# A change to a kernel

A Trainium2 kernel in raw Bass. Each change is traced through the code before it is run; then its result is given, and at the end why.

## The inputs

From the reference program:

~~~python
kernel_name = 'mk_decoder_preln_d2_seqx_r4_c4dda0'
~~~

The reference program's inputs, by name, type and shape:

~~~text
x: float32 [16, 100, 256]
ctx_1024: float32 [16, 361, 256]
mask_BxS2_ik1: int32 [16, 361]
L0_attn_ln1_g: float32 [256]
L0_attn_ln1_b: float32 [256]
L0_attn_Wq: float32 [256, 1024]
L0_attn_bq: float32 [1024]
L0_attn_Wk: float32 [256, 1024]
L0_attn_bk: float32 [1024]
L0_attn_Wv: float32 [256, 1024]
L0_attn_bv: float32 [1024]
L0_attn_Wg: float32 [256, 1024]
L0_attn_bg: float32 [1024]
L0_attn_decay_logit: float32 [16]
L0_attn_Wo: float32 [1024, 256]
L0_attn_bo: float32 [256]
L0_attn_ln2_g: float32 [256]
L0_attn_ln2_b: float32 [256]
L0_attn_W1: float32 [256, 1024]
L0_attn_b1: float32 [1024]
L0_attn_W2: float32 [1024, 256]
L0_attn_b2: float32 [256]
L0_xattn_Wq: float32 [256, 16, 64]
L0_xattn_bq: float32 [16, 64]
L0_xattn_Wk: float32 [256, 16, 64]
L0_xattn_bk: float32 [16, 64]
L0_xattn_Wv: float32 [256, 16, 64]
L0_xattn_bv: float32 [16, 64]
L0_xattn_Wo: float32 [16, 64, 256]
L0_xattn_bo: float32 [256]
L0_ffn_weight: float32 [256, 256]
L0_ffn_bias: float32 [256]
L0_ffn_delta_w: float32 [256, 8]
L0_ffn_delta_act: float32 [1]
L1_attn_W_attn: float32 [768, 256]
L1_attn_b_attn: float32 [768]
L1_attn_W_proj: float32 [256, 256]
L1_attn_b_proj: float32 [256]
L1_attn_rel_emb: float32 [32, 16]
L1_xattn_Wq: float32 [256, 256]
L1_xattn_Wk: float32 [256, 256]
L1_xattn_Wv: float32 [256, 256]
L1_ffn_w_gate: float32 [768, 256]
L1_ffn_w_up: float32 [768, 256]
L1_ffn_w_down: float32 [256, 768]
~~~

## The kernel

This version passes the check below. Parts that the changes do not touch are left out, as marked.

~~~python
from contextlib import ExitStack, contextmanager
import numpy as np
import concourse.bass as bass
from concourse import mybir
ALU = mybir.AluOpType
ACT = mybir.ActivationFunctionType
F32 = mybir.dt.float32
I32 = mybir.dt.int32
F32R = mybir.dt.float32r
AX_X = mybir.AxisListType.X
AXES_XY = mybir.AxisListType.XY
ds = bass.ds
B, T, D = 16, 100, 256
S = 361
P = 128
KD = D // P
H, DH = 16, 64
C = H * DH
KC = C // P
DH1 = D // H
G = 4
NG = B // G
N = G * T
I1 = 768
KI = I1 // P
BLOCK = 32
KS = [(k * P, min(P, S - k * P)) for k in range((S + P - 1) // P)]
NS = len(KS)
SP = S + S % 2
PI = 16
EPS = 1e-5
ROUND = 12582912.0
EXPONENT = 0x7F800000
BUCKETS, MAX_DISTANCE = 32, 128
LINE = 2 * T - 1
MASKED = -1e30
MASK_FILL = -99999.0
VECTORS = [("L0_attn_ln1_g", 2), ("L0_attn_ln1_b", 2), ("L0_attn_bq", 8), ("L0_attn_bk", 8), ("L0_attn_bv", 8),
# ... lines 39 to 44 left out
NV = _n
def vec_col(vec, name, c):
    return vec[:, COL[name] + c:COL[name] + c + 1]
class Chain:
    def __init__(self, engine, sem):
        self.engine, self.sem, self.base, self.n = engine, sem, 0, 0
    def link(self, instruction):
        instruction.then_inc(self.sem, 1)
        self.n += 1
        self.engine.wait_ge(self.sem, self.base + self.n)
    @contextmanager
    def rounds(self, i, count, per, first=0):
        before = self.base + self.n
        self.base, self.n = i * per + (before - first * per), 0
        yield
        assert self.n == per, f"a round links {self.n} ops, not {per}"
        self.base, self.n = before + count * per, 0
def decoder_kernel(nc, a, out):
    with ExitStack() as ctx:
        def sem(name):
            return ctx.enter_context(nc.semaphore(name))
        def sb(name, shape, dt=F32, scope=ctx):
            return scope.enter_context(nc.sbuf_tensor(name, shape, dt))
        bank = [ctx.enter_context(nc.psum_tensor(f"bank{k}", [P, 512], F32)) for k in range(8)]
        ident = sb("ident", [P, P])
# ... lines 70 to 82 left out
        wv1 = sb("wv1", [P, KD, D])
        wproj = sb("wproj", [P, KD, D])
        bq1 = sb("bq1", [P, 4])
        bk1 = sb("bk1", [P, 4])
# ... lines 87 to 174 left out
            relb = sb("relb", [T, 4, 4, T], scope=s)
            bproj = sb("bproj", [T, D], scope=s)
            bv1 = sb("bv1", [T, D], scope=s)
            mirror = sb("mirror", [T, T], scope=s)
            zTb = sb("zTb", [P, KD, 2 * T], scope=s)
            q1T = sb("q1T", [P, 4, 2 * T], scope=s)
            k1T = sb("k1T", [P, 4, 2 * T], scope=s)
            v1 = sb("v1", [T, 2, H, DH1 + 1], scope=s)
            s1 = sb("s1", [T, 2, H, T], scope=s)
            p1T = sb("p1T", [T, 2, H, T], scope=s)
            mx1 = sb("mx1", [T, 2, H], scope=s)
            rs1 = sb("rs1", [T, 2, H], scope=s)
            y1 = sb("y1", [T, 2, D], scope=s)
            y1T = sb("y1T", [P, 2, KD, T], scope=s)
# ... lines 189 to 207 left out
        scratch = nc.dram_tensor("line_scratch", [H, LINE], F32, kind="Internal").ap()
# ... lines 209 to 224 left out
        xa_s, xa_max, xa_exp, xa_p = sem("xa_s"), sem("xa_max"), sem("xa_exp"), sem("xa_p")
        xa_t, xa_pT, xa_av, xa_o, xa_wo, xa_x = sem("xa_t"), sem("xa_pT"), sem("xa_av"), sem("xa_o"), sem("xa_wo"), sem("xa_x")
        ff_q, ff_t, ff_c, ff_mm, ff_x = sem("ff_q"), sem("ff_t"), sem("ff_c"), sem("ff_mm"), sem("ff_x")
        a1_zb, a1_qkv, a1_sb, a1_s, a1_sub = sem("a1_zb"), sem("a1_qkv"), sem("a1_sb"), sem("a1_s"), sem("a1_sub")
        a1_exp, a1_t, a1_ca, a1_cd, a1_av = sem("a1_exp"), sem("a1_t"), sem("a1_ca"), sem("a1_cd"), sem("a1_av")
        a1_v = sem("a1_v")
        a1_y, a1_yt, a1_yc, a1_pr, a1_x, a1_ones = sem("a1_y"), sem("a1_yt"), sem("a1_yc"), sem("a1_pr"), sem("a1_x"), sem("a1_ones")
        xc_in = [sem(f"xc_in{r}") for r in range(G)]
        x1_mask = sem("x1_mask")
# ... lines 234 to 243 left out
        VEC_DMAS = len(VECTORS) + 1
        BIAS_DMAS = 4 + 8
        RAW_DMAS = 9 + 2
        prep_all = {"transposes": 0}
        def quads():
            jobs = []
            for k in range(KD):
                jobs.append([(raw_attn[:, m, k * P:(k + 1) * P], None) for m in range(4)] + [("qk", k, 0)])
            jobs.append([(raw_attn[:, 4 + m, k * P:(k + 1) * P], None) for k in range(KD) for m in range(2)] + [("v", wv1, 0)])
            jobs.append([(raw_proj[:, m, k * P:(k + 1) * P], None) for k in range(KD) for m in range(2)] + [("v", wproj, 0)])
            jobs.append([(raw_v[:, m, k * P:(k + 1) * P], None) for k in range(KD) for m in range(2)] + [("v", wvx, 0)])
            for need, raw, dst in ((1, raw_up, wup), (2, raw_gate, wgate)):
                for k in range(KD):
                    jobs.append([(raw[:, m, k * P:(k + 1) * P], None) for m in range(4)] + [("cols", dst[:, k, 0:4 * P], need)])
                jobs.append([(raw[:, 4 + m, k * P:(k + 1) * P], None) for k in range(KD) for m in range(2)] + [("tail", dst, need)])
            for i in range(3):
                jobs.append([(raw_down[:, m, (2 * i + j) * P:(2 * i + j + 1) * P], None) for j in range(2) for m in range(2)]
                            + [("down", i, 3)])
            jobs.append([(raw_ffn[:, m, k * P:(k + 1) * P], None) for k in range(KD) for m in range(2)] + [("ffn", wffn, 4)])
            return jobs
        JOBS = quads()
        SB = [[5, 6, 7, 0], [1, 2, 3, 4]]
        TURN = {1: 3 * NG + 1, 2: 4 * NG + 2, 3: 4 * NG + 3, 4: 4 * NG + 4}
        HEAD = range(H)
        TAIL = {0: H - 3, 1: H - 2, 3: H - 1}
        def item_bank(n):
            return bank[(n + 1) % 3 if n < 8 else n - 5 if n < 10 else (n - 10) % 3]
        def copied(n, odd):
            return n + 1 if n < 10 else 10 + (n - 10) // 2 + (1 if (n - 10) % 2 >= odd else 0)
        COPIED = 13
        def pair(c, e):
            return slice(e * DH, (e + 1) * DH), 2 * c + e
        @block.sync
        def _(sp):
            sp.dma_start(x[:], a["x"].rearrange("b t d -> t b d")).then_inc(x_in, 16)
            sp.dma_start(ident[:], a["identity"]).then_inc(consts_in, 16)
            sp.dma_start(onehot[:], a["bucket_onehot"]).then_inc(consts_in, 16)
            sp.dma_start(rel[0:BUCKETS, :], a["L1_attn_rel_emb"]).then_inc(consts_in, 16)
# ... lines 282 to 299 left out
            for k, dst in enumerate((bq1, bk1)):
                for j in range(4):
                    src = battn[k * D:(k + 1) * D].rearrange("(c j d) -> j d c", j=4, d=DH1)[j]
                    sp.dma_start(dst[32 * j:32 * j + DH1, :], src, allow_slow_non_contiguous=True).then_inc(bias_in, 16)
            sp.wait_ge(prep_line, 1)
            sp.dma_start(scratch, line[:]).then_inc(line_in, 16)
# ... lines 306 to 310 left out
            def load_ctx(b):
                src = a["ctx_1024"][b]
                for k, (k0, n) in enumerate(KS):
                    sp.dma_start(cx[0:n, k, :], src[..., k0:k0 + n, :] if len(src.shape) == 2 else src[:, k0:k0 + n, :]
                                 .rearrange("a s d -> s (a d)")).then_inc(cx_in, 16)
# ... lines 316 to 320 left out
            sp.wait_ge(ff_x, NG + 1)
            sp.dma_start(bproj[:], a["L1_attn_b_proj"].partition_broadcast(T)).then_inc(relb_in, 16)
            sp.dma_start(bv1[:], battn[2 * D:3 * D].partition_broadcast(T)).then_inc(relb_in, 16)
            sp.dma_start(mirror[:], a["mirror"]).then_inc(relb_in, 16)
            for j in range(4):
                src = bass.AP(tensor=scratch.tensor, offset=j * LINE, ap=[[1, T], [4 * LINE, 4], [1, T]])
                sp.dma_start(relb[:, j], src).then_inc(relb_in, 16)
            def load_1(b, r):
                src, m = a["ctx_1024"][b], a["mask_BxS2_ik1"][b]
                if len(src.shape) == 3:
                    src, m = src.rearrange("a s d -> (a s) d"), m.rearrange("a s -> (a s)")
                for k, (k0, n) in enumerate(KS):
                    sp.dma_start(xc[0:n, r, k, :], src[k0:k0 + n, :]).then_inc(xc_in[r], 16)
                sp.dma_start(mask_i[:, r, :], m.partition_broadcast(T)).then_inc(xc_in[r], 16)
# ... lines 335 to 374 left out
        def _(pe):
# ... lines 376 to 383 left out
            def transposes(banks, count):
                for k in range(KD):
                    for t in range(G):
                        mm = pe.transpose(bank[banks + k][:, t * T:(t + 1) * T], u[:, t, k * P:(k + 1) * P],
                                          ident[0:T, 0:T])
                    mm.then_inc(count, 1)
            def norm_transposes(n):
                with pe.Fori(0, NG) as g:
                    pe.wait_ge(ln_z[n], g + 1)
                    transposes(0, ln_t[n])
                    pe.wait_ge(ln_done[n], KD * g + KD)
            def all_transposes(n):
                for g in range(NG):
                    pe.wait_ge(ln_z[n], g + 1)
                    if g >= 2:
                        pe.wait_ge(ln_done[n], KD * (g - 1))
                    for k in range(KD):
                        for t in range(G):
                            mm = pe.transpose(bank[KD * (g % 2) + k][:, t * T:(t + 1) * T],
                                              z[:, G * g + t, k * P:(k + 1) * P], ident[0:T, 0:T])
                        mm.then_inc(ln_t[n], 1)
                pe.wait_ge(ln_done[n], KD * NG)
# ... lines 406 to 459 left out
            def split_matmul(o, wh, wl, mh, ml, start, stop):
                pe.matmul(o, wh, mh, start=start, stop=False)
                pe.matmul(o, wh, ml, start=False, stop=False)
                return pe.matmul(o, wl, mh, start=False, stop=stop)
            def context(k, o):
                for kt, (k0, r) in enumerate(KS):
                    mm = pe.transpose(o[:, k0:k0 + r], cx[0:r, kt, k * P:(k + 1) * P], ident[0:r, 0:r])
                mm.then_inc(xa_ct, 1)
            def transposed(b, j, first=False):
                pe.wait_ge(xa_p, H * b + j + 1)
                if j >= 2 or not first:
                    pe.wait_ge(xa_pT, H * b + j - 1)
                for kt, (k0, r) in enumerate(KS):
                    mm = pe.transpose(bank[3 + j % 2][0:r, kt * T:(kt + 1) * T], prob[:, j % 4, k0:k0 + r], ident[0:T, 0:T])
                mm.then_inc(xa_t, 1)
            def weighted(b, m, first=False):
                pe.wait_ge(xa_pT, H * b + 2 * m + 2)
                if m >= 2 or not first:
                    pe.wait_ge(xa_o, KC * b + m - 1)
                for kt, (k0, r) in enumerate(KS):
                    mm = pe.matmul(bank[5 + m % 2][:, 0:2 * T], vv[0:r, kt, m * P:(m + 1) * P], pT[0:r, m % 2, kt, :],
                                   start=(kt == 0), stop=(kt == NS - 1))
                mm.then_inc(xa_av, 1)
            def output_product(b, o=bank[7]):
                if b is not None:
                    pe.wait_ge(xa_oT, KC * b + KC)
                for m in range(KC):
                    mm = split_matmul(o[0:T, 0:D], oTh[:, m, :], oTl[:, m, :], wxoh[:, m, :], wxol[:, m, :], m == 0, m == KC - 1)
                mm.then_inc(xa_wo, 1)
            def batch(b, first, last):
                pe.wait_ge(xa_cl, KD * b + KD)
                for n in range(PI):
# ... lines 492 to 527 left out
                for h in HEAD:
# ... lines 529 to 536 left out
                    split_matmul(bank[h % 3][0:T, 0:SP], qzh[:, h, :], qzl[:, h, :], kTh[:, h // 2, :], kTl[:, h // 2, :],
                                 True, True).then_inc(xa_s, 1)
                    if h >= 3:
                        transposed(b, h - 3, first)
# ... lines 541 to 581 left out
            pe.wait_ge(relb_in, 112)
            pe.wait_ge(bias_in, 16 * BIAS_DMAS)
            pe.wait_ge(a1_ones, 1)
            with pe.Fori(0, B // 2) as i:
                for n, w in enumerate((wq1, wk1)):
                    for m in range(4):
                        for k in range(KD):
                            mm = pe.matmul(bank[2 * n + m // 2][:, (m % 2) * 2 * T:(m % 2 + 1) * 2 * T],
                                           w[:, k, m * P:(m + 1) * P], zT[:, k, ds(2 * T * i, 2 * T)],
                                           start=(k == 0), stop=(k == KD - 1))
                        if m % 2:
                            mm.then_inc(a1_qkv, 1)
                pe.wait_ge(a1_zb, i + 1)
                for p in range(2):
                    for k in range(KD):
                        mm = pe.matmul(bank[4][0:T, p * D:(p + 1) * D], zTb[:, k, p * T:(p + 1) * T], wv1[:, k, :],
                                       start=(k == 0), stop=(k == KD - 1))
                mm.then_inc(a1_qkv, 1)
                pe.wait_ge(a1_sb, 4 * i + 4)
                for p in range(2):
                    for j in range(4):
                        if p == 1 and j == 3:
                            pe.wait_ge(a1_v, i + 1)
                        for c in range(4):
                            dst = bank[SB[p][j]][0:T, c * T:(c + 1) * T]
                            pe.matmul(dst, mirror[:], relb[:, j, c, :], start=True, stop=False)
                            mm = pe.matmul(dst, q1T[32 * j:32 * j + 32, c, p * T:(p + 1) * T],
                                           k1T[32 * j:32 * j + 32, c, p * T:(p + 1) * T], start=False, stop=True)
                        mm.then_inc(a1_s, 1)
                for p in range(2):
                    for j in range(4):
                        pe.wait_ge(a1_exp, 8 * i + 4 * p + j + 1)
                        for c in range(4):
                            mm = pe.transpose(bank[SB[p][j]][0:T, c * T:(c + 1) * T], s1[:, p, 4 * j + c, :], ident[0:T, 0:T])
                        mm.then_inc(a1_t, 1)
                for p in range(2):
                    pe.wait_ge(a1_ca, 4 * i + 2 * p + 2)
                    pe.wait_ge(a1_cd, 4 * i + 2 * p + 2)
                    pe.wait_ge(a1_v, i + 1)
                    for j in range(4):
                        for c in range(4):
                            h = 4 * c + j
                            mm = pe.matmul(bank[5 + p][0:T, h * 17:(h + 1) * 17], p1T[:, p, 4 * j + c, :], v1[:, p, h, :],
                                           start=True, stop=True)
                    mm.then_inc(a1_av, 1)
                for p in range(2):
                    pe.wait_ge(a1_y, 2 * i + p + 1)
                    for k in range(KD):
                        mm = pe.transpose(bank[(7, 0)[p]][:, k * T:(k + 1) * T], y1[:, p, k * P:(k + 1) * P], ident[0:T, 0:T])
                    mm.then_inc(a1_yt, 1)
                for p in range(2):
                    pe.wait_ge(a1_yc, 2 * i + p + 1)
                    for k in range(KD):
                        mm = pe.matmul(bank[1 + p][0:T, 0:D], y1T[:, p, k, :], wproj[:, k, :], start=(k == 0), stop=(k == KD - 1))
                    mm.then_inc(a1_pr, 1)
                pe.wait_ge(a1_x, i + 1)
            all_transposes(3)
            with pe.Fori(0, NG) as g:
                for m in range(KD):
# ... lines 641 to 688 left out
            def spread(n):
                rows_n = T if n == 0 else P
                pe.wait_ge(f1_am, n + 1)
                pe.transpose(bank[7][0:1, 0:rows_n], amax[0:rows_n, 60:61], ident[0:rows_n, 0:rows_n]).then_inc(f1_amt, 1)
                pe.wait_ge(f1_sc, n + 1)
                pe.matmul(bank[7][:, 256:257], ones[0:1, :], sc[0:1, 30:31], start=True, stop=True).then_inc(f1_scb, 1)
            spread(0)
            norm_transposes(4)
# ... lines 697 to 717 left out
        def _(act):
            def deviation(turn):
                act.wait_ge(var_ready, turn)
                nc.scalar.activation(std, moments[:, :, 1], ACT.Sqrt, bias=eps[0:T, :]).then_inc(std_ready, 1)
            def column(name, c):
                return vec[:, COL[name] + c:COL[name] + c + 1]
            def norm_copies(n, first_turn, per):
                with act.Fori(0, NG) as g:
                    for r in range(per):
                        deviation(first_turn + per * g + r + 1)
                    for k in range(KD):
                        act.wait_ge(ln_t[n], KD * g + k + 1)
                        dst = zT[:, k, ds(N * g, N)]
                        if n == 0:
                            nc.scalar.activation(dst, bank[k][:, 0:N], ACT.Identity, scale=column("L0_attn_ln1_g", k),
                                                 bias=column("L0_attn_ln1_b", k)).then_inc(ln_done[n], 1)
                        else:
                            nc.scalar.copy(dst, bank[k][:, 0:N]).then_inc(ln_done[n], 1)
# ... lines 736 to 744 left out
            def all_copies(n, turn):
                act.wait_ge(var_ready, turn)
                nc.scalar.activation(std_all[:], moments_all[:, :, 1], ACT.Sqrt, bias=eps[0:T, :]).then_inc(std_ready, 1)
                for g in range(NG):
                    for k in range(KD):
                        act.wait_ge(ln_t[n], KD * g + k + 1)
                        nc.scalar.copy(zT[:, k, N * g:N * (g + 1)], bank[KD * (g % 2) + k][:, 0:N]).then_inc(ln_done[n], 1)
# ... lines 752 to 782 left out
            with act.Fori(0, NG) as g:
                for c in range(KC):
# ... lines 785 to 789 left out
                    nc.scalar.activation(gate0[:, p, :], bank[4 * p + 3][:, 0:N], ACT.Sigmoid,
                                         bias=column("L0_attn_bg", c)).then_inc(l0_g, 1)
                deviation(2 * NG + g + 1)
                for k in range(KD):
                    act.wait_ge(l0_t, KD * g + k + 1)
                    nc.scalar.activation(zT[:, k, ds(N * g, N)], bank[4 + k][:, 0:N], ACT.Identity,
                                         scale=column("L0_attn_ln2_g", k), bias=column("L0_attn_ln2_b", k)).then_inc(l0_h, 1)
                for c in range(KC):
                    act.wait_ge(l0_w1, KC * g + c + 1)
                    nc.scalar.activation(outs[:, c, :], bank[c % 4][:, 0:N], ACT.Gelu,
                                         bias=column("L0_attn_b1", c)).then_inc(l0_gelu, 1)
            all_copies(1, TURN[1])
            act.wait_ge(wx_in, 64)
# ... lines 803 to 806 left out
            act.wait_ge(xa_wl, 3)
            def probabilities(b, j, first=False):
                m = j // 2
                if j % 2 == 0 and (m >= 2 or not first):
                    act.wait_ge(xa_av, KC * b + m - 1)
                act.wait_ge(xa_t, H * b + j + 1)
                src = bank[3 + j % 2]
                half = slice((j % 2) * T, (j % 2 + 1) * T)
                nc.scalar.copy(pT[:, m % 2, 0:2, half], src[:, 0:2 * T].rearrange("p (k q) -> p k q", k=2))
                r = KS[2][1]
                nc.scalar.copy(pT[0:r, m % 2, 2, half], src[0:r, 2 * T:3 * T]).then_inc(xa_pT, 1)
            def heads_out(b, m, first=False):
                if m >= 2 or not first:
                    act.wait_ge(xa_oT, KC * b + m - 1)
                act.wait_ge(xa_av, KC * b + m + 1)
                nc.scalar.copy(pairs[:, m % 2, :], bank[5 + m % 2][:, 0:2 * T]).then_inc(xa_o, 1)
            def act_batch(b, first, last):
                if not first:
                    heads_out(b - 1, KC - 3)
                for n in range(PI):
# ... lines 827 to 829 left out
                    if n < 8:
                        nc.scalar.activation(kTh[:, n, :], o[:, 0:SP], ACT.Identity,
                                             bias=column("L0_xattn_bk", n)).then_inc(xa_act, 1)
                    elif n < 10:
                        for m in range(4):
# ... lines 835 to 880 left out
            act.wait_ge(bias_in, 16 * BIAS_DMAS)
            nc.scalar.mul(bq1[:], bq1[:], DH1 ** -0.5).then_inc(act_link, 1)
            act.wait_ge(act_link, 3)
            with act.Fori(0, B // 2) as i:
                nc.scalar.copy(zTb[:], zT[:, :, ds(2 * T * i, 2 * T)]).then_inc(a1_zb, 1)
                for p in range(2):
                    for j in range(4):
                        act.wait_ge(a1_sub, 8 * i + 4 * p + j + 1)
                        nc.scalar.activation(s1[:, p, 4 * j:4 * j + 4, :], s1[:, p, 4 * j:4 * j + 4, :],
                                             ACT.Exp).then_inc(a1_exp, 1)
                for p in range(2):
                    for j in range(2):
                        act.wait_ge(a1_t, 8 * i + 4 * p + j + 1)
                        nc.scalar.copy(p1T[:, p, 4 * j:4 * j + 4, :], bank[SB[p][j]][0:T, 0:4 * T]
                                       .rearrange("k (c q) -> k c q", c=4)).then_inc(a1_ca, 1)
                for p in range(2):
                    act.wait_ge(a1_yt, 2 * i + p + 1)
                    nc.scalar.copy(y1T[:, p], bank[(7, 0)[p]][:, 0:KD * T].rearrange("p (k q) -> p k q", k=KD))\
                        .then_inc(a1_yc, 1)
            all_copies(3, TURN[3])
            with act.Fori(0, NG) as g:
                for m in range(KD):
                    act.wait_ge(x1_q, KD * g + m + 1)
# ... lines 904 to 920 left out
            act.wait_ge(var_ready, TURN[4])
            nc.scalar.activation(std_all[:], moments_all[:, :, 1], ACT.Sqrt, bias=eps[0:T, :]).then_inc(std_ready, 1)
            with act.Fori(0, NG) as g:
                for k in range(KD):
# ... lines 925 to 931 left out
            def rounded(turn, g, col):
                part = gt[:, :, ds(N * g, N)]
                nc.scalar.activation(part, part, ACT.Identity, scale=sc[:, col:col + 1], bias=sc[:, 32:33]).then_inc(f1_r, 1)
            def sigmoid(g):
                act.wait_ge(f1_g, g + 1)
                act.wait_ge(f1_p, g + 1)
                nc.scalar.activation(tm[:, 0], gt[:, :, ds(N * g, N)], ACT.Sigmoid).then_inc(act_link, 1)
                act.wait_ge(act_link, g + 4)
                nc.scalar.activation(tm[:, 0], tm[:, 0], ACT.Identity, scale=65536.0, bias=sc[:, 32:33]).then_inc(f1_sig, 1)
            act.wait_ge(f1_ca, 2 * KI * NG)
            act.wait_ge(f1_k, 1)
# ... lines 943 to 952 left out
        def _(dve):
# ... lines 954 to 970 left out
            def all_rows(turn):
                for b in range(B):
                    ins = nc.vector.bn_stats(stats_all[:, b, :], x[:, b, :])
                link(ins)
                for b in range(B):
                    ins = nc.vector.bn_aggr(moments_all[:, b, :], stats_all[:, b, :])
                ins.then_inc(var_ready, 1)
                dve.wait_ge(std_ready, turn)
                link(nc.vector.reciprocal(rstd_all[:], std_all[:]))
            def all_normalized(group):
                for b in range(G * group, G * group + G):
                    ins = nc.vector.tensor_scalar(z[:, b, :], x[:, b, :], moments_all[:, b, 0:1], rstd_all[:, b:b + 1],
                                                  ALU.subtract, ALU.mult)
                return ins
            def row_of(tensor, g, t):
                return tensor[:, ds(G * g + t, 1), :].rearrange("p a d -> p (a d)")
            def norm(n):
                all_rows(TURN[n])
                for g in range(NG):
                    all_normalized(g).then_inc(ln_z[n], 1)
            def blocks(ap):
                return ap.rearrange("p (n e) -> p n e", e=BLOCK)
            def over(ap, n):
                return ap.unsqueeze(2).broadcast_to([ap.shape[0], n, BLOCK])
            def fp4(src, n, scale, inv, va, vb, by):
                link(nc.vector.tensor_reduce(scale, blocks(src), AX_X, ALU.max, apply_absolute_value=True))
                link(nc.vector.tensor_scalar(scale, scale, 1e-30, None, ALU.max))
                link(nc.vector.tensor_scalar(inv.bitcast(I32), scale.bitcast(I32), EXPONENT, None, ALU.bitwise_and))
                link(by())
                link(nc.vector.reciprocal(inv, scale))
                link(nc.vector.tensor_tensor(blocks(va), blocks(src), over(inv, n), ALU.mult))
                link(nc.vector.tensor_scalar(va, va, 6.0, -6.0, ALU.min, ALU.max))
                link(nc.vector.tensor_scalar(vb.bitcast(I32), va.bitcast(I32), EXPONENT, None, ALU.bitwise_and))
                link(nc.vector.tensor_scalar(vb, vb, 1.0, ROUND / 2, ALU.max, ALU.mult))
                link(nc.vector.tensor_tensor(va, va, vb, ALU.add))
                link(nc.vector.tensor_tensor(va, va, vb, ALU.subtract))
# ... lines 1007 to 1067 left out
            def rest(dst, src, high, bias=None):
                if bias is None:
                    return nc.vector.tensor_tensor(dst, src, high.bitcast(F32), ALU.subtract)
                return nc.vector.scalar_tensor_tensor(dst, src, bias, high.bitcast(F32), ALU.add, ALU.subtract)
            def normalized(b, j):
                dve.wait_ge(xa_exp, H * b + j + 1)
                link(nc.vector.reciprocal(rsum[:, j:j + 1], psum_[:, j:j + 1]))
                nc.vector.tensor_scalar(prob[:, j % 4, :], prob[:, j % 4, :], rsum[:, j:j + 1], None,
                                        ALU.mult).then_inc(xa_p, 1)
            def added(b):
                dve.wait_ge(xa_wo, b + 2)
                row = x[:, ds(b, 1), :].rearrange("p a d -> p (a d)")
                link(nc.vector.tensor_tensor(row, bank[7][0:T, 0:D], row, ALU.add))
                nc.vector.tensor_tensor(row, row, bo1[:], ALU.add).then_inc(xa_x, 1)
            def dve_batch(b, first, last):
                if not first:
                    normalized(b - 1, H - 2)
# ... lines 1085 to 1107 left out
                for h in HEAD:
# ... lines 1109 to 1111 left out
                    nc.vector.tensor_reduce(nmx[:, h:h + 1], bank[h % 3][0:T, 0:S], AX_X, ALU.max,
                                            negate=True).then_inc(xa_max, 1)
                    if not last and h in (3, 9):
                        k = h // 9
# ... lines 1116 to 1128 left out
            dve.wait_ge(xa_wo, 1)
            nc.vector.tensor_tensor(bo1[:], bank[5][0:T, 0:D], bo1[:], ALU.add).then_inc(xa_x, 1)
            dve.wait_ge(xa_x, 1)
            for k in range(KD):
# ... lines 1133 to 1142 left out
            def quantized(g):
                link(layer_norm(lambda t: row_of(x, g, t), lambda t: u[:, t, :], TURN[1] + g + 1))
                flat = u[:].rearrange("p t d -> p (t d)")
                n = G * D // BLOCK
                fp4(flat, n, fscale[:], finv[:], fa[:], fb[:],
                    lambda: nc.vector.tensor_scalar(fscale[:], finv[:], 0.25, act_scale[0:T, 0:1], ALU.mult, ALU.mult))
                nc.vector.tensor_tensor(blocks(flat), blocks(fa[:]), over(fscale[:], n), ALU.mult).then_inc(ff_q, 1)
            def products_added(g):
                for t in range(G):
                    dve.wait_ge(ff_mm, G * g + t + 1)
                    row = row_of(x, g, t)
                    link(nc.vector.tensor_tensor(row, bank[4 + t][0:T, 0:D], row, ALU.add))
                    ins = nc.vector.tensor_tensor(row, row, bffn[:], ALU.add)
                ins.then_inc(ff_x, 1)
# ... lines 1157 to 1165 left out
            dve.wait_ge(relb_in, 112)
            dve.wait_ge(a1_ones, 1)
            dve.wait_ge(act_link, 3)
            with dve.Fori(0, B // 2) as i, chain.rounds(i, B // 2, 8 + 2 * 3):
                for n, (dst, bias) in enumerate(((q1T, bq1), (k1T, bk1))):
                    for m in (0, 2):
                        dve.wait_ge(a1_qkv, 5 * i + 2 * n + m // 2 + 1)
                        nc.vector.tensor_tensor(dst[:, m:m + 2, :], bank[2 * n + m // 2][:, 0:4 * T]
                                                .rearrange("p (m q) -> p m q", m=2),
                                                bias[:, m:m + 2].unsqueeze(2).broadcast_to([P, 2, 2 * T]),
                                                ALU.add).then_inc(a1_sb, 1)
                dve.wait_ge(a1_qkv, 5 * i + 5)
                heads = lambda ap: ap.rearrange("p (h d) -> p h d", d=DH1)
                for p in range(2):
                    ins = nc.vector.tensor_tensor(v1[:, p, :, 0:DH1], heads(bank[4][0:T, p * D:(p + 1) * D]), heads(bv1[:]),
                                                  ALU.add)
                ins.then_inc(a1_v, 1)
                for p in range(2):
                    for j in range(4):
                        dve.wait_ge(a1_s, 8 * i + 4 * p + j + 1)
                        src = bank[SB[p][j]][0:T, 0:4 * T].rearrange("q (c k) -> q c k", c=4)
                        mx = mx1[:, p, 4 * j:4 * j + 4]
                        link(nc.vector.tensor_reduce(mx, src, AX_X, ALU.max))
                        nc.vector.tensor_tensor(s1[:, p, 4 * j:4 * j + 4, :], src, mx.unsqueeze(2).broadcast_to([T, 4, T]),
                                                ALU.subtract).then_inc(a1_sub, 1)
                for p in range(2):
                    for j in range(2, 4):
                        dve.wait_ge(a1_t, 8 * i + 4 * p + j + 1)
                        nc.vector.tensor_copy(p1T[:, p, 4 * j:4 * j + 4, :], bank[SB[p][j]][0:T, 0:4 * T]
                                              .rearrange("k (c q) -> k c q", c=4)).then_inc(a1_cd, 1)
                for p in range(2):
                    dve.wait_ge(a1_av, 2 * i + p + 1)
                    av = bank[5 + p][0:T, 0:H * (DH1 + 1)].rearrange("q (h e) -> q h e", h=H)
                    link(nc.vector.reciprocal(rs1[:, p], av[:, :, DH1]))
                    nc.vector.tensor_tensor(heads(y1[:, p]), av[:, :, 0:DH1], rs1[:, p].unsqueeze(2).broadcast_to([T, H, DH1]),
                                            ALU.mult).then_inc(a1_y, 1)
                for p in range(2):
                    dve.wait_ge(a1_pr, 2 * i + p + 1)
                    row = x[:, ds(2 * i + p, 1), :].rearrange("p a d -> p (a d)")
                    link(nc.vector.tensor_tensor(row, bank[1 + p][0:T, 0:D], row, ALU.add))
                    link(nc.vector.tensor_tensor(row, row, bproj[:], ALU.add))
                dve.sem_inc(a1_x, 1)
            norm(3)
            with dve.Fori(0, NG) as g, chain.rounds(g, NG, 4 * G):
                for r in range(G):
# ... lines 1211 to 1217 left out
                for r in range(G):
# ... lines 1219 to 1221 left out
                    link(nc.vector.tensor_tensor(sx[:, r, :], sx[:, r, :], mask_n[:, r, :], ALU.add))
                    nc.vector.tensor_reduce(nmx2[:, r:r + 1], sx[:, r, :], AX_X, ALU.max, negate=True).then_inc(x1_m, 1)
                for r in range(G):
                    dve.wait_ge(x1_e, G * g + r + 1)
# ... lines 1226 to 1228 left out
                    nc.vector.scalar_tensor_tensor(row, bank[2 + r % 2][0:T, 0:D], rsum2[:, r:r + 1], row, ALU.mult,
                                                   ALU.add).then_inc(x1_x, 1)
            dve.wait_ge(x1_x, B)
            def common_scale(n, rows_n, unit=1.0):
                part = (lambda r: unit) if isinstance(unit, float) else (lambda r: unit[0:r, :])
                dve.wait_ge(f1_amt, n + 1)
                link(nc.vector.tensor_reduce(sc[0:1, 31:32], bank[7][0:1, 0:rows_n], AX_X, ALU.max))
                link(nc.vector.tensor_scalar(sc[0:1, 31:32], sc[0:1, 31:32], part(1), 1.0 / 32767.0, ALU.mult, ALU.mult))
                nc.vector.tensor_scalar(sc[0:1, 30:31], sc[0:1, 31:32], 1e-12, None, ALU.max).then_inc(f1_sc, 1)
                dve.wait_ge(f1_scb, n + 1)
                link(nc.vector.tensor_copy(sc[:, n:n + 1], bank[7][:, 256:257]))
                link(nc.vector.reciprocal(sc[:, 8 + n:9 + n], sc[:, n:n + 1]))
                link(nc.vector.tensor_scalar(sc[:, 16 + n:17 + n], sc[:, 8 + n:9 + n], part(P), None, ALU.mult))
            def quantize(dst, src, mid, n):
                r = src.shape[0]
                link(nc.vector.tensor_scalar(mid, src, sc[0:r, 8 + n:9 + n], ROUND, ALU.mult, ALU.add))
                link(nc.vector.tensor_scalar(mid, mid, ROUND, 32767.0, ALU.subtract, ALU.min))
                return nc.vector.tensor_scalar(dst, mid, -32768.0, sc[0:r, n:n + 1], ALU.max, ALU.mult)
# ... lines 1247 to 1251 left out
            nc.vector.tensor_reduce(amax[0:T, 60:61], z[:].rearrange("p b d -> p (b d)"), AX_X, ALU.max,
                                    apply_absolute_value=True).then_inc(f1_am, 1)
            common_scale(0, T)
            with dve.Fori(0, NG) as g, chain.rounds(g, NG, 2):
                quantize(u[:], z[:, ds(G * g, G), :], u[:], 0).then_inc(ln_z[4], 1)
                dve.wait_ge(ln_t[4], KD * g + KD)
            def widest(src, col):
                return nc.vector.tensor_reduce(amax[:, ds(col, 1)], src, AXES_XY, ALU.max, apply_absolute_value=True)
            def all_widest(first):
                nc.vector.tensor_reduce(amax[:, 60:61], amax[:, first:first + NG], AX_X, ALU.max).then_inc(f1_am, 1)
            cols = lambda tensor, g: tensor[:, :, ds(N * g, N)]
            with dve.Fori(0, NG) as g, chain.rounds(g, NG, 1):
                dve.wait_ge(f1_ca, KI * g + KI)
                link(widest(cols(up, g), g))
            def unrounded(part):
                return nc.vector.tensor_scalar(part, part, ROUND, 32767.0, ALU.subtract, ALU.min)
# ... lines 1268 to 1280 left out
            def gate_quantized(g):
                dve.wait_ge(f1_r, g + 1)
                part = cols(gt, g)
                link(unrounded(part))
                nc.vector.tensor_scalar(part, part, -32768.0, sc[:, 2:3], ALU.max, ALU.mult).then_inc(f1_g, 1)
            def gated(g):
                part = cols(gt, g)
                dve.wait_ge(f1_sig, g + 1)
                link(nc.vector.tensor_scalar(tm[:, 0], tm[:, 0], ROUND, 0.0, ALU.subtract, ALU.max))
                nc.vector.scalar_tensor_tensor(part, tm[:, 0], 65535.0, part, ALU.min, ALU.mult).then_inc(f1_p, 1)
                dve.wait_ge(f1_p, g + 2)
                link(widest(part, g + 2 * NG))
# ... lines 1293 to 1322 left out
def bucket_table():
    distance = np.arange(LINE) - (T - 1)
    back = np.maximum(-distance, 0)
    exact = BUCKETS // 2
    far = exact + (np.log(np.maximum(back, 1) / exact) / np.log(MAX_DISTANCE / exact) * (BUCKETS - exact)).astype(np.int64)
    bucket = np.where(back < exact, back, np.minimum(far, BUCKETS - 1))
    table = np.zeros((BUCKETS + 1, LINE), np.float32)
    table[bucket, np.arange(LINE)] = 1.0
    table[BUCKETS] = np.where(distance > 0, MASKED, 0.0)
    return table
_INS = ["x", "ctx_1024", "mask_BxS2_ik1"] + ["L0_attn_" + n for n in (
# ... lines 1334 to 1338 left out
def kernel(**inputs):
# ... lines 1340 to 1349 left out
    for name, v in data.items():
        arrays[f"in_{name}_dram"] = v
        aps[name] = nc.dram_tensor(f"in_{name}_dram", v.shape, _mybir.dt.from_np(v.dtype), kind="ExternalInput").ap()
    out = nc.dram_tensor("out_dram", (B, T, D), F32, kind="ExternalOutput").ap()
# ... lines 1354 to 1357 left out
~~~

## The check

Each version is built for the chip and then run in the instruction-level simulator with its race detector on. The run must end, and the outputs must be finite and agree with the reference within bounds. A version can fail by a data race, a semaphore race, a deadlock, NaN or inf, wrong values, a read of memory that it has not written, or a refusal by the build. The simulator fills memory that was never written with NaN and refuses most reads of bytes that still belong to an earlier tile. The race detector takes semaphore waits and drains, with what follows from them, as order. Queue order serves between TensorE's matmuls and transposes, except in the row-tile case below; on another engine it does not order a compute instruction's write after an earlier compute instruction's read, whatever the distance. It also counts as data races, when nothing orders them, two engines on one PSUM bank and 32-partition quadrant, reads included; two matmuls from different row tiles of one tiling mode into one bank and quadrant; and two Pool instructions in which different Q7 cores both read or both write the same 16 partitions, the cores being counted from each operand's start partition. A wait on an engine's compute instruction covers its earlier compute instructions. Most reads of SBUF or PSUM bytes last written under another tensor's name are refused, padding included.

## Change 1, to the kernel above

~~~diff
--- before.py
+++ after.py
@@ -225,9 +225,10 @@
         xa_s, xa_max, xa_exp, xa_p = sem("xa_s"), sem("xa_max"), sem("xa_exp"), sem("xa_p")
         xa_t, xa_pT, xa_av, xa_o, xa_wo, xa_x = sem("xa_t"), sem("xa_pT"), sem("xa_av"), sem("xa_o"), sem("xa_wo"), sem("xa_x")
         ff_q, ff_t, ff_c, ff_mm, ff_x = sem("ff_q"), sem("ff_t"), sem("ff_c"), sem("ff_mm"), sem("ff_x")
-        a1_zb, a1_qkv, a1_sb, a1_s, a1_sub = sem("a1_zb"), sem("a1_qkv"), sem("a1_sb"), sem("a1_s"), sem("a1_sub")
+        a1_zb, a1_qk, a1_sb, a1_s, a1_sum, a1_max = (sem("a1_zb"), sem("a1_qk"), sem("a1_sb"), sem("a1_s"), sem("a1_sum"),
+                                                     sem("a1_max"))
         a1_exp, a1_t, a1_ca, a1_cd, a1_av = sem("a1_exp"), sem("a1_t"), sem("a1_ca"), sem("a1_cd"), sem("a1_av")
-        a1_v = sem("a1_v")
+        a1_v, a1_vm, a1_rb = sem("a1_v"), sem("a1_vm"), sem("a1_rb")
         a1_y, a1_yt, a1_yc, a1_pr, a1_x, a1_ones = sem("a1_y"), sem("a1_yt"), sem("a1_yc"), sem("a1_pr"), sem("a1_x"), sem("a1_ones")
         xc_in = [sem(f"xc_in{r}") for r in range(G)]
         x1_mask = sem("x1_mask")
@@ -262,7 +263,8 @@
             jobs.append([(raw_ffn[:, m, k * P:(k + 1) * P], None) for k in range(KD) for m in range(2)] + [("ffn", wffn, 4)])
             return jobs
         JOBS = quads()
-        SB = [[5, 6, 7, 0], [1, 2, 3, 4]]
+        PAIRS, SETS = B // 2, range(8)
+        SB, TB = [7, 4, 2, 3, 0, 1, 5, 6], [7, 4, 5, 6, 7, 4, 5, 6]
         TURN = {1: 3 * NG + 1, 2: 4 * NG + 2, 3: 4 * NG + 3, 4: 4 * NG + 4}
         HEAD = range(H)
         TAIL = {0: H - 3, 1: H - 2, 3: H - 1}
@@ -582,59 +584,83 @@
             pe.wait_ge(relb_in, 112)
             pe.wait_ge(bias_in, 16 * BIAS_DMAS)
             pe.wait_ge(a1_ones, 1)
-            with pe.Fori(0, B // 2) as i:
+            for j in range(4):
+                mm = pe.matmul(bank[j][0:T, 0:4 * T], mirror[:], relb[:, j].rearrange("q c k -> q (c k)"), start=True, stop=True)
+            mm.then_inc(a1_rb, 1)
+            pe.wait_ge(a1_sb, 1)
+            def queries_keys(i, first=False):
                 for n, w in enumerate((wq1, wk1)):
                     for m in range(4):
+                        r = 2 * n + m // 2
+                        if m % 2 == 0 and not first:
+                            pe.wait_ge(a1_sum, 8 * i - 8 + r + 3)
                         for k in range(KD):
-                            mm = pe.matmul(bank[2 * n + m // 2][:, (m % 2) * 2 * T:(m % 2 + 1) * 2 * T],
+                            mm = pe.matmul(bank[SB[r + 2]][:, (m % 2) * 2 * T:(m % 2 + 1) * 2 * T],
                                            w[:, k, m * P:(m + 1) * P], zT[:, k, ds(2 * T * i, 2 * T)],
                                            start=(k == 0), stop=(k == KD - 1))
                         if m % 2:
-                            mm.then_inc(a1_qkv, 1)
+                            mm.then_inc(a1_qk, 1)
+            def values(i):
                 pe.wait_ge(a1_zb, i + 1)
                 for p in range(2):
                     for k in range(KD):
-                        mm = pe.matmul(bank[4][0:T, p * D:(p + 1) * D], zTb[:, k, p * T:(p + 1) * T], wv1[:, k, :],
+                        mm = pe.matmul(bank[2][0:T, p * D:(p + 1) * D], zTb[:, k, p * T:(p + 1) * T], wv1[:, k, :],
                                        start=(k == 0), stop=(k == KD - 1))
-                mm.then_inc(a1_qkv, 1)
-                pe.wait_ge(a1_sb, 4 * i + 4)
+                mm.then_inc(a1_vm, 1)
+            def two_batches(i, last):
+                for n in SETS:
+                    p, j = divmod(n, 4)
+                    if n == 2:
+                        pe.wait_ge(a1_v, i + 1)
+                    if n == 6:
+                        pe.wait_ge(a1_x, 2 * i + 1)
+                    for c in range(4):
+                        mm = pe.matmul(bank[SB[n]][0:T, c * T:(c + 1) * T], q1T[32 * j:32 * j + 32, c, p * T:(p + 1) * T],
+                                       k1T[32 * j:32 * j + 32, c, p * T:(p + 1) * T], start=True, stop=True)
+                    mm.then_inc(a1_s, 1)
+                if not last:
+                    queries_keys(i + 1)
+                for n in SETS:
+                    p, j = divmod(n, 4)
+                    pe.wait_ge(a1_exp, 8 * i + n + 1)
+                    if n in (2, 3):
+                        pe.wait_ge(a1_sum, 8 * i + n + 5)
+                    if n >= 4:
+                        pe.wait_ge((a1_ca, a1_cd)[n % 2], 4 * i + (n - 4) // 2 + 1)
+                    for c in range(4):
+                        mm = pe.transpose(bank[TB[n]][0:T, c * T:(c + 1) * T], s1[:, p, 4 * j + c, :], ident[0:T, 0:T])
+                    mm.then_inc(a1_t, 1)
+                pe.wait_ge(a1_ca, 4 * i + 4)
+                pe.wait_ge(a1_cd, 4 * i + 4)
+                if not last:
+                    pe.wait_ge(a1_sb, 4 * i + 9)
                 for p in range(2):
-                    for j in range(4):
-                        if p == 1 and j == 3:
-                            pe.wait_ge(a1_v, i + 1)
-                        for c in range(4):
-                            dst = bank[SB[p][j]][0:T, c * T:(c + 1) * T]
-                            pe.matmul(dst, mirror[:], relb[:, j, c, :], start=True, stop=False)
-                            mm = pe.matmul(dst, q1T[32 * j:32 * j + 32, c, p * T:(p + 1) * T],
-                                           k1T[32 * j:32 * j + 32, c, p * T:(p + 1) * T], start=False, stop=True)
-                        mm.then_inc(a1_s, 1)
-                for p in range(2):
-                    for j in range(4):
-                        pe.wait_ge(a1_exp, 8 * i + 4 * p + j + 1)
-                        for c in range(4):
-                            mm = pe.transpose(bank[SB[p][j]][0:T, c * T:(c + 1) * T], s1[:, p, 4 * j + c, :], ident[0:T, 0:T])
-                        mm.then_inc(a1_t, 1)
-                for p in range(2):
-                    pe.wait_ge(a1_ca, 4 * i + 2 * p + 2)
-                    pe.wait_ge(a1_cd, 4 * i + 2 * p + 2)
-                    pe.wait_ge(a1_v, i + 1)
                     for j in range(4):
                         for c in range(4):
                             h = 4 * c + j
-                            mm = pe.matmul(bank[5 + p][0:T, h * 17:(h + 1) * 17], p1T[:, p, 4 * j + c, :], v1[:, p, h, :],
+                            mm = pe.matmul(bank[p][0:T, h * 17:(h + 1) * 17], p1T[:, p, 4 * j + c, :], v1[:, p, h, :],
                                            start=True, stop=True)
                     mm.then_inc(a1_av, 1)
+                if not last:
+                    values(i + 1)
                 for p in range(2):
                     pe.wait_ge(a1_y, 2 * i + p + 1)
                     for k in range(KD):
-                        mm = pe.transpose(bank[(7, 0)[p]][:, k * T:(k + 1) * T], y1[:, p, k * P:(k + 1) * P], ident[0:T, 0:T])
+                        mm = pe.transpose(bank[3][:, (2 * p + k) * T:(2 * p + k + 1) * T], y1[:, p, k * P:(k + 1) * P],
+                                          ident[0:T, 0:T])
                     mm.then_inc(a1_yt, 1)
                 for p in range(2):
                     pe.wait_ge(a1_yc, 2 * i + p + 1)
                     for k in range(KD):
-                        mm = pe.matmul(bank[1 + p][0:T, 0:D], y1T[:, p, k, :], wproj[:, k, :], start=(k == 0), stop=(k == KD - 1))
+                        mm = pe.matmul(bank[5 + p][0:T, 0:D], y1T[:, p, k, :], wproj[:, k, :], start=(k == 0), stop=(k == KD - 1))
                     mm.then_inc(a1_pr, 1)
-                pe.wait_ge(a1_x, i + 1)
+            queries_keys(0, True)
+            pe.wait_ge(a1_sb, 5)
+            values(0)
+            with pe.Fori(0, PAIRS - 1) as i:
+                two_batches(i, False)
+            two_batches(PAIRS - 1, True)
+            pe.wait_ge(a1_x, B + 1)
             all_transposes(3)
             with pe.Fori(0, NG) as g:
                 for m in range(KD):
@@ -881,22 +907,47 @@
             act.wait_ge(bias_in, 16 * BIAS_DMAS)
             nc.scalar.mul(bq1[:], bq1[:], DH1 ** -0.5).then_inc(act_link, 1)
             act.wait_ge(act_link, 3)
-            with act.Fori(0, B // 2) as i:
+            act.wait_ge(a1_rb, 1)
+            for j in range(4):
+                ins = nc.scalar.copy(relb[:, j].rearrange("q c k -> q (c k)"), bank[j][0:T, 0:4 * T])
+            ins.then_inc(a1_sb, 1)
+            def queries_keys_out(i, r):
+                dst, bias = ((q1T, bq1), (k1T, bk1))[r // 2]
+                act.wait_ge(a1_qk, 4 * i + r + 1)
+                for m in range(2):
+                    c = 2 * (r % 2) + m
+                    ins = nc.scalar.activation(dst[:, c, :], bank[SB[r + 2]][:, m * 2 * T:(m + 1) * 2 * T], ACT.Identity,
+                                               bias=bias[:, c:c + 1])
+                ins.then_inc(a1_sb, 1)
+            def features(i):
                 nc.scalar.copy(zTb[:], zT[:, :, ds(2 * T * i, 2 * T)]).then_inc(a1_zb, 1)
-                for p in range(2):
-                    for j in range(4):
-                        act.wait_ge(a1_sub, 8 * i + 4 * p + j + 1)
-                        nc.scalar.activation(s1[:, p, 4 * j:4 * j + 4, :], s1[:, p, 4 * j:4 * j + 4, :],
-                                             ACT.Exp).then_inc(a1_exp, 1)
-                for p in range(2):
-                    for j in range(2):
-                        act.wait_ge(a1_t, 8 * i + 4 * p + j + 1)
-                        nc.scalar.copy(p1T[:, p, 4 * j:4 * j + 4, :], bank[SB[p][j]][0:T, 0:4 * T]
-                                       .rearrange("k (c q) -> k c q", c=4)).then_inc(a1_ca, 1)
+            def act_two_batches(i, last):
+                for n in SETS:
+                    p, j = divmod(n, 4)
+                    act.wait_ge(a1_max, 8 * i + n + 1)
+                    for h in range(4 * j, 4 * j + 4):
+                        ins = nc.scalar.activation(s1[:, p, h, :], s1[:, p, h, :], ACT.Exp, bias=mx1[:, p, h:h + 1])
+                    ins.then_inc(a1_exp, 1)
+                    if not last and n in (3, 5, 6, 7):
+                        queries_keys_out(i + 1, (n - 2) // 2 if n < 6 else n - 4)
+                if not last:
+                    act.wait_ge(a1_vm, i + 1)
+                    features(i + 1)
+                for n in SETS[::2]:
+                    p, j = divmod(n, 4)
+                    act.wait_ge(a1_t, 8 * i + n + 1)
+                    nc.scalar.copy(p1T[:, p, 4 * j:4 * j + 4, :], bank[TB[n]][0:T, 0:4 * T]
+                                   .rearrange("k (c q) -> k c q", c=4)).then_inc(a1_ca, 1)
                 for p in range(2):
                     act.wait_ge(a1_yt, 2 * i + p + 1)
-                    nc.scalar.copy(y1T[:, p], bank[(7, 0)[p]][:, 0:KD * T].rearrange("p (k q) -> p k q", k=KD))\
+                    nc.scalar.copy(y1T[:, p], bank[3][:, p * KD * T:(p + 1) * KD * T].rearrange("p (k q) -> p k q", k=KD))\
                         .then_inc(a1_yc, 1)
+            for r in range(4):
+                queries_keys_out(0, r)
+            features(0)
+            with act.Fori(0, PAIRS - 1) as i:
+                act_two_batches(i, False)
+            act_two_batches(PAIRS - 1, True)
             all_copies(3, TURN[3])
             with act.Fori(0, NG) as g:
                 for m in range(KD):
@@ -1166,45 +1217,50 @@
             dve.wait_ge(relb_in, 112)
             dve.wait_ge(a1_ones, 1)
             dve.wait_ge(act_link, 3)
-            with dve.Fori(0, B // 2) as i, chain.rounds(i, B // 2, 8 + 2 * 3):
-                for n, (dst, bias) in enumerate(((q1T, bq1), (k1T, bk1))):
-                    for m in (0, 2):
-                        dve.wait_ge(a1_qkv, 5 * i + 2 * n + m // 2 + 1)
-                        nc.vector.tensor_tensor(dst[:, m:m + 2, :], bank[2 * n + m // 2][:, 0:4 * T]
-                                                .rearrange("p (m q) -> p m q", m=2),
-                                                bias[:, m:m + 2].unsqueeze(2).broadcast_to([P, 2, 2 * T]),
-                                                ALU.add).then_inc(a1_sb, 1)
-                dve.wait_ge(a1_qkv, 5 * i + 5)
-                heads = lambda ap: ap.rearrange("p (h d) -> p h d", d=DH1)
+            heads = lambda ap: ap.rearrange("p (h d) -> p h d", d=DH1)
+            def values_out(i):
+                dve.wait_ge(a1_vm, i + 1)
                 for p in range(2):
-                    ins = nc.vector.tensor_tensor(v1[:, p, :, 0:DH1], heads(bank[4][0:T, p * D:(p + 1) * D]), heads(bv1[:]),
+                    ins = nc.vector.tensor_tensor(v1[:, p, :, 0:DH1], heads(bank[2][0:T, p * D:(p + 1) * D]), heads(bv1[:]),
                                                   ALU.add)
                 ins.then_inc(a1_v, 1)
-                for p in range(2):
-                    for j in range(4):
-                        dve.wait_ge(a1_s, 8 * i + 4 * p + j + 1)
-                        src = bank[SB[p][j]][0:T, 0:4 * T].rearrange("q (c k) -> q c k", c=4)
-                        mx = mx1[:, p, 4 * j:4 * j + 4]
-                        link(nc.vector.tensor_reduce(mx, src, AX_X, ALU.max))
-                        nc.vector.tensor_tensor(s1[:, p, 4 * j:4 * j + 4, :], src, mx.unsqueeze(2).broadcast_to([T, 4, T]),
-                                                ALU.subtract).then_inc(a1_sub, 1)
-                for p in range(2):
-                    for j in range(2, 4):
-                        dve.wait_ge(a1_t, 8 * i + 4 * p + j + 1)
-                        nc.vector.tensor_copy(p1T[:, p, 4 * j:4 * j + 4, :], bank[SB[p][j]][0:T, 0:4 * T]
-                                              .rearrange("k (c q) -> k c q", c=4)).then_inc(a1_cd, 1)
+            def dve_two_batches(i, last):
+                for n in range(len(SETS) + 1):
+                    if n < len(SETS):
+                        p, j = divmod(n, 4)
+                        dve.wait_ge(a1_s, 8 * i + n + 1)
+                        nc.vector.tensor_tensor(s1[:, p, 4 * j:4 * j + 4, :], bank[SB[n]][0:T, 0:4 * T]
+                                                .rearrange("q (c k) -> q c k", c=4), relb[:, j], ALU.add).then_inc(a1_sum, 1)
+                    if n:
+                        p, j = divmod(n - 1, 4)
+                        dve.wait_ge(a1_sum, 8 * i + n)
+                        nc.vector.tensor_reduce(mx1[:, p, 4 * j:4 * j + 4], s1[:, p, 4 * j:4 * j + 4, :], AX_X, ALU.max,
+                                                negate=True).then_inc(a1_max, 1)
+                for n in SETS[1::2]:
+                    p, j = divmod(n, 4)
+                    dve.wait_ge(a1_t, 8 * i + n + 1)
+                    nc.vector.tensor_copy(p1T[:, p, 4 * j:4 * j + 4, :], bank[TB[n]][0:T, 0:4 * T]
+                                          .rearrange("k (c q) -> k c q", c=4)).then_inc(a1_cd, 1)
                 for p in range(2):
                     dve.wait_ge(a1_av, 2 * i + p + 1)
-                    av = bank[5 + p][0:T, 0:H * (DH1 + 1)].rearrange("q (h e) -> q h e", h=H)
+                    av = bank[p][0:T, 0:H * (DH1 + 1)].rearrange("q (h e) -> q h e", h=H)
                     link(nc.vector.reciprocal(rs1[:, p], av[:, :, DH1]))
                     nc.vector.tensor_tensor(heads(y1[:, p]), av[:, :, 0:DH1], rs1[:, p].unsqueeze(2).broadcast_to([T, H, DH1]),
                                             ALU.mult).then_inc(a1_y, 1)
+                if not last:
+                    values_out(i + 1)
                 for p in range(2):
                     dve.wait_ge(a1_pr, 2 * i + p + 1)
                     row = x[:, ds(2 * i + p, 1), :].rearrange("p a d -> p (a d)")
-                    link(nc.vector.tensor_tensor(row, bank[1 + p][0:T, 0:D], row, ALU.add))
-                    link(nc.vector.tensor_tensor(row, row, bproj[:], ALU.add))
-                dve.sem_inc(a1_x, 1)
+                    link(nc.vector.tensor_tensor(row, bank[5 + p][0:T, 0:D], row, ALU.add))
+                    nc.vector.tensor_tensor(row, row, bproj[:], ALU.add).then_inc(a1_x, 1)
+            dve.sem_inc(a1_x, 1)
+            dve.wait_ge(a1_sb, 1)
+            values_out(0)
+            with dve.Fori(0, PAIRS - 1) as i, chain.rounds(i, PAIRS - 1, 4):
+                dve_two_batches(i, False)
+            dve_two_batches(PAIRS - 1, True)
+            dve.wait_ge(a1_x, B + 1)
             norm(3)
             with dve.Fori(0, NG) as g, chain.rounds(g, NG, 4 * G):
                 for r in range(G):
~~~

### Trace

1. The hunks in order.
- Semaphores: `a1_qkv` and `a1_sub` go; `a1_qk`, `a1_sum`, `a1_max`, `a1_vm`, `a1_rb` come.
- `SB` becomes [7,4,2,3,0,1,5,6]; new `TB` = [7,4,5,6,7,4,5,6]; `PAIRS` = 8.
- TensorE: the mirror product runs once into banks 0 to 3; q/k go to `SB[r+2]` = banks 2,3,0,1; values to bank 2; scores to `SB[n]`; transposes to `TB[n]`; av to banks 0,1; y transposes, both p, to bank 3; projection to banks 5,6.
- ScalarE: overwrites `relb` from banks 0 to 3, evacuates q/k with bias, runs Exp with bias `mx1`, copies even sets to `p1T`, copies `y1T` from bank 3.
- VectorE: adds `relb` to scores, negated max, odd copies, `a1_x` counted per row plus one initial increment.

2. Prologue. The four mirror matmuls read `relb` and the last raises `a1_rb`; ScalarE waits `a1_rb` 1 before overwriting `relb`. Output is 400 fp32 columns, inside one bank. TensorE waits `a1_sb` 1 before `queries_keys(0, True)` rewrites banks 2,3,0,1, and VectorE has `dve.wait_ge(a1_sb, 1)` before reading `relb`. The four `queries_keys_out(0, r)` bring `a1_sb` to 5, which `pe.wait_ge(a1_sb, 5)` asks before `values(0)` writes bank 2. Only ScalarE raises `a1_sb` in the printed lines. The waits that free banks 0 to 3 from the earlier phase lie in left-out lines.

3. Scores, i = 0. Set n = 2 writes bank 2, which `values_out(0)` reads; `pe.wait_ge(a1_v, i + 1)` orders them. Banks 3, 0, 1 were last read by ScalarE, covered by `a1_sb` 5. At n = 6, `a1_x >= 2i+1`: 1 for i = 0 (the `sem_inc`), 3 for i = 1, meaning both rows of pair 0 have left banks 5 and 6. Consecutive sets use different row tiles (partitions 32j) and different banks. The last writes to those banks before the scores contract over 128 or 100 partitions, a different tiling mode.

4. `queries_keys(i+1)` waits `a1_sum >= 8i + r + 3`. For r = 0 that is the third add of pair i, set n = 2, bank 2; r = 3 gives 8i+6, set 5, bank 1. Each matches `SB[r+2]`.

5. Can ScalarE overwrite `q1T`/`k1T` for pair i+1 while scores of pair i still read them? `queries_keys_out` waits `a1_qk >= 4(i+1)+r+1`, raised by matmuls that follow all score matmuls; a wait on an engine's compute instruction covers its earlier compute instructions. The r values are n=3: 0, n=5: 1, n=6: 2, n=7: 3, in order. TensorE waits `a1_sb >= 4i+9` before av writes banks 0,1: 9 after pair 0, 33 at i = 6, equal to 5 + 4·7. That wait also precedes `values(i+1)`, the bank 3 transposes and the next scores.

6. Exp and transposes. Exp n waits `a1_max` 8i+n+1, after a reduce that waits `a1_sum`. Transposes n = 0, 1 into banks 7, 4 follow `a1_exp`, hence the adds that read those banks. For n = 2, 3 (banks 5, 6) `a1_sum >= 8i+7, 8i+8` are sets 6 and 7, which read banks 5 and 6. For n = 4 to 7 the waits are `a1_ca` 4i+1, `a1_cd` 4i+1, `a1_ca` 4i+2, `a1_cd` 4i+2: the copies of sets 0 to 3 from the same banks. The `TB` reuse is ordered throughout. No cycle appears: ScalarE's wait on `a1_qk` at n = 3 needs only `a1_sum`, which needs only `a1_s`.

7. `zTb` reuse. `features(i+1)` waits `a1_vm >= i+1`, so `values(i)` has finished reading; `values(i+1)` waits `a1_zb >= i+2`. `v1` is rewritten by `values_out(i+1)` after `a1_vm` i+2, from matmuls later than the av matmuls that read it, so both buffers are safe.

8. The y transposes. The passing code used `bank[(7, 0)[p]]`, one bank for each p. The new code writes `bank[3][:, (2 * p + k) * T:(2 * p + k + 1) * T]`: columns 0 to 200 for p = 0, 200 to 400 for p = 1, on all 128 partitions. ScalarE reads `bank[3][:, p * KD * T:(p + 1) * KD * T]` after `act.wait_ge(a1_yt, 2 * i + p + 1)`. Is the p = 0 copy ordered against the p = 1 transposes?
- At i = 0 the p = 0 copy waits `a1_yt >= 1`, raised by the second p = 0 transpose only. The p = 1 transposes come later on TensorE, so this wait does not cover them.
- The p = 1 transposes wait only `a1_y >= 2`. That increment is VectorE's multiply for p = 1, which waited on `a1_av` 2 and its chain link; neither follows ScalarE's `y1T` copy.
- The first `pe.wait_ge(a1_yc, ...)` stands in the projection loop, after both p of the transposes.

So ScalarE's read of columns 0 to 200 and TensorE's write of columns 200 to 400 have no order in either direction, in one bank and the same four quadrants. The Trainium skill, "PSUM — Partial Sum Buffer", states that a different address within the same bank and quadrant still collides, and the check counts two engines on one bank and quadrant as a data race. This is met in the first trip, i = 0, and again in every pair.

9. Remaining places. Next scores into bank 3 (n = 3) follow the waits `a1_yc` 2i+1, 2i+2, so that reuse holds. Bank 2: `values(i+1)` against VectorE's add of set 2 is covered by step 4's wait. Banks 0,1: next scores follow `a1_y` 2i+2. Projection into banks 5,6 follows `a1_ca`/`a1_cd` 4i+4. `s1` rewrite for pair i+1 follows `a1_pr`, later than the transposes and thus Exp; `mx1` is ordered by the same chain.

10. Counts. Each round links one reciprocal and one add per p, 4 in all, matching `chain.rounds(i, PAIRS - 1, 4)`; the tail call continues from the updated base. `a1_x` ends at 1 + 16 = 17 = B + 1. The `sem_inc` on `a1_x` is a sequencer increment followed much later by datapath increments, which depend through `a1_pr` on TensorE having passed the wait for 1, so that wait has a single source.

11. Values and legality. Exp with bias −max gives exp(s − max); the bias is a [T,1] SBUF slice. Each VectorE add has one PSUM input. The q bias was scaled before `act_link` 3. No SBUF tensor is added, and the semaphore count rises by three. The parts of `batch`, `act_batch`, `dve_batch` and `kernel` left out are not judged.

12. Weighing. The build appears legal, the counts agree and no deadlock was found. The one fault is step 8: bank 3 read by ScalarE for p = 0 and written by TensorE for p = 1 with no semaphore between them, an absence of order that holds on every schedule from pair 0. The forecast is a data race reported as a PSUM bank conflict on bank 3.

Verdict before the run: it fails with a data race (chance of passing: 5 in 100).

### Result

The version failed with a data race.

~~~text
PsumBankConflict: PSUM bank conflict (core 0): Activation READ(bank3) and the earlier PE WRITE(bank3) both use PSUM bank 3, partitions 0-31, and nothing orders them: the earlier instruction is PE instruction #5003 and engine Activation is only synchronized with PE instructions through #5001.
Prior Instruction I-2221 :  PE Matmult out=[dt.float32@bank3_set+300:[[512, 128], [1, 100]]] in=[dt.float32@ident_set:[[128, 100], [1, 100]], dt.float32@y1_set+384:[[512, 100], [1, 128]]] start_tensor_calc=True stop_tensor_calc=True is_transpose=True tile_size=(128, 128) tile_position=(0, 0)  update:S[a1_yt]++1
Current Instruction I-3728 : ACT TensorCopy wait:S[a1_yt]>=R[Activation_tmp_3725] out=[dt.float32@y1T_set:[[400, 128], [1, 200]]] in=[dt.float32@bank3_set:[[512, 128], [1, 200]]]  update:S[a1_yc]++1
~~~

## Trying a fix

Step 8 found this. PE #5003 is the p = 1, k = 1 transpose (`bank3_set+300`, `y1_set+384`); the ScalarE copy of 200 columns from offset 0 is p = 0, ordered through #5001 only. A separate bank for p = 1 is needed: bank 7, already released by `a1_ca`.

~~~diff
--- before.py
+++ after.py
@@ -647,5 +647,5 @@
                     pe.wait_ge(a1_y, 2 * i + p + 1)
                     for k in range(KD):
-                        mm = pe.transpose(bank[3][:, (2 * p + k) * T:(2 * p + k + 1) * T], y1[:, p, k * P:(k + 1) * P],
+                        mm = pe.transpose(bank[(3, 7)[p]][:, k * T:(k + 1) * T], y1[:, p, k * P:(k + 1) * P],
                                           ident[0:T, 0:T])
                     mm.then_inc(a1_yt, 1)
@@ -941,5 +941,5 @@
                 for p in range(2):
                     act.wait_ge(a1_yt, 2 * i + p + 1)
-                    nc.scalar.copy(y1T[:, p], bank[3][:, p * KD * T:(p + 1) * KD * T].rearrange("p (k q) -> p k q", k=KD))\
+                    nc.scalar.copy(y1T[:, p], bank[(3, 7)[p]][:, 0:KD * T].rearrange("p (k q) -> p k q", k=KD))\
                         .then_inc(a1_yc, 1)
             for r in range(4):
~~~

The p = 0 copy and the p = 1 transposes now use banks 3 and 7. Bank 7 last held transposed set 4, whose copy precedes the `a1_ca` 4i+4 wait; the next scores there follow `a1_yc` 2i+2. No semaphore count, link count or tensor size changes. The remaining risk is a second fault hidden behind the first, in a later pair or in lines left out; the printed waits show none. Chance of passing: 88 in 100.

The patched version passed the check.

The run confirms the separate banks in the simulator; the patched version was not run on a chip. The patch cures the fault, adds no wait, and gives up only the sharing of bank 3 by both p. "A separate bank for p = 1 is needed" is too strong: a wait for `a1_yc` 2i+1 before the p = 1 transposes would also supply the order. The printed code shows no other place to mend.

## Why change 1 failed

The deciding rule is in the message and agrees with the Trainium skill, "PSUM — Partial Sum Buffer": two engines on one bank and quadrant collide even on disjoint columns. The original kernel was protected by `bank[(7, 0)[p]]`, one bank per p.

A chip would be harmed whenever the two overlap in time: the same page reports a collision error and mostly wrong data for the reader (not run).

The trace in hindsight. The forecast was right. Step 8 decided it, naming the bank, the columns and the missing order. Its placing of the conflict at i = 0 is likely; the message names no trip. Step 11 has one false statement, "Each VectorE add has one PSUM input": `tensor_tensor(row, row, bproj[:], ALU.add)` has none, which is legal and changes nothing. Step 6's "needs only `a1_sum`, which needs only `a1_s`" is also too narrow: TensorE reaches that `a1_qk` only past its score waits on `a1_v` and `a1_x`, which earlier VectorE work raises, so the finding of no cycle stands. The counts recount correctly: `a1_sb` 5 and 33, `a1_x` 17, four links a round, three more semaphores. Steps 2 and 3 rested on left-out lines for the banks' earlier users; the patched version leaves those accesses unchanged and passed, which settles that doubt for the simulator only. No second fault showed.

To carry over. When a change moves two outputs from separate PSUM banks into different columns of one bank, check that the wait before each reader covers every TensorE write to that bank and quadrant that is not itself held behind the read. A per-slice semaphore count that served separate banks no longer suffices by itself.
